# A change to a kernel

A Trainium2 kernel in raw Bass. Each change is traced through the code before it is run; then its result is given, and at the end why.

## The inputs

From the reference program:

~~~python
kernel_name = 'mk_xattn_ffn_d4_seqx_r4_e9e46a'
~~~

The reference program's inputs, by name, type and shape:

~~~text
x: float32 [16, 112, 256]
ctx_1024: float32 [16, 375, 256]
mask_BxS_ik0: int32 [16, 112]
mask_1xSxS2_ff0: float32 [1, 112, 375]
L0_xattn_wq: float32 [256, 256]
L0_xattn_wk: float32 [256, 256]
L0_xattn_wv: float32 [256, 256]
L0_xattn_wo: float32 [256, 256]
L0_xattn_bq: float32 [256]
L0_xattn_bk: float32 [256]
L0_xattn_bv: float32 [256]
L0_xattn_bo: float32 [256]
L0_ffn_Wg: float32 [256, 8]
L0_ffn_W1: float32 [8, 256, 1024]
L0_ffn_b1: float32 [8, 1024]
L0_ffn_W2: float32 [8, 1024, 256]
L0_ffn_b2: float32 [8, 256]
L1_xattn_kernel_q: float32 [1, 1, 256, 256]
L1_xattn_kernel_k: float32 [1, 1, 256, 256]
L1_xattn_kernel_v: float32 [1, 1, 256, 256]
L1_xattn_bias_q: float32 [256]
L1_xattn_bias_k: float32 [256]
L1_xattn_bias_v: float32 [256]
L1_ffn_ln1_g: float32 [256]
L1_ffn_ln1_b: float32 [256]
L1_ffn_Wqkv: float32 [256, 768]
L1_ffn_Wproj: float32 [256, 256]
L1_ffn_ln2_g: float32 [256]
L1_ffn_ln2_b: float32 [256]
L1_ffn_Wgate: float32 [256, 8]
L1_ffn_W1: float32 [8, 256, 1024]
L1_ffn_b1: float32 [8, 1024]
L1_ffn_W2: float32 [8, 1024, 256]
L1_ffn_b2: float32 [8, 256]
L2_xattn_Wq: float32 [256, 1024]
L2_xattn_Wk: float32 [256, 1024]
L2_xattn_Wv: float32 [256, 1024]
L2_xattn_Wo: float32 [1024, 256]
L2_ffn_w_gate: float32 [256, 8]
L2_ffn_b_gate: float32 [8]
L2_ffn_W1: float32 [8, 256, 1024]
L2_ffn_b1: float32 [8, 1024]
L2_ffn_W2: float32 [8, 1024, 256]
L2_ffn_b2: float32 [8, 256]
L3_xattn_W_Query: float32 [256, 1024]
L3_xattn_W_Key: float32 [256, 1024]
L3_xattn_W_Value: float32 [256, 1024]
L3_xattn_W_Output: float32 [1024, 256]
L3_xattn_B_Query: float32 [1024]
L3_xattn_B_Key: float32 [1024]
L3_xattn_B_Value: float32 [1024]
L3_xattn_B_Output: float32 [256]
L3_ffn_router_w: float32 [16, 256]
L3_ffn_router_bias: float32 [16]
L3_ffn_up_proj: float32 [16, 256, 128]
L3_ffn_gate_proj: float32 [16, 256, 128]
L3_ffn_down_proj: float32 [16, 128, 256]
L3_ffn_sh_gate: float32 [256, 256]
L3_ffn_sh_up: float32 [256, 256]
L3_ffn_sh_down: float32 [256, 256]
~~~

## The kernel

This version passes the check below. Parts that the changes do not touch are left out, as marked.

~~~python
from contextlib import ExitStack
import concourse.bass as bass
from concourse import mybir
# ... lines 4 to 9 stand in the diff
B, T, D = 16, 112, 256
S, SJ, J = 375, 125, 3
P = 128
DC = D // P
H = 16
# ... lines 15 to 21 stand in the diff
    def at(self, n):
        return n + self.start
    def stage_over(self, n):
        self.start += n
class Batch:
    def __init__(self, i, k):
        self.n = 2 * i + k
        self.half = i + k // 2
        self.par = k % 2
        self.i, self.k = i, k
    def __add__(self, d):
        return Batch(self.i, self.k + d)
def before(b, h, d):
    return (b, h - d) if h >= d else (b + -1, h - d + H)
class Core:
    def __init__(self, nc, ctx):
        self.nc, self.ctx, self.counters = nc, ctx, {}
        self.bank = [ctx.enter_context(nc.psum_tensor(f"bank{i}", [P, HALF], F32)) for i in range(8)]
    def keep(self, name, shape, dt=F32):
        return self.ctx.enter_context(self.nc.sbuf_tensor(name, shape, dt))
    def counter(self, name):
        if name not in self.counters:
            start = 0 if name in BY_POOL_DMA else CREDIT
            self.counters[name] = Counter(self.ctx.enter_context(self.nc.semaphore(name)), start)
        return self.counters[name]
def load_start(nc, core, x_in, ident_in):
    loaded = core.counter("start_loaded")
    with nc.Block() as block:
        @block.gpsimd
        def _(pool):
            for s in core.counters.values():
                if s.start:
                    pool.sem_inc(s.sem, s.start)
            pool.memset(core.neg_half[:, :], -0.5)
            pool.memset(core.ones[:, :], 1.0)
            pool.memset(core.h_all[:, :, :], 0.0).then_inc(core.filled_sem, 1)
        @block.sync
        def _(sp):
            sp.dma_start(core.ident[:, :], ident_in).then_inc(core.start_sem, 16)
            sp.dma_start(core.x[:, :, :], x_in.rearrange("b t d -> t b d")).then_inc(core.start_sem, 16)
            sp.wait_ge(core.filled_sem, 1)
            for r in range(core.slots_in.shape[0] // (B * T)):
# ... lines 64 to 69 stand in the diff
        @block.sync
        def _(sp):
            sp.dma_start(out.rearrange("b t d -> t b d"), core.x[:, :, :]).then_inc(stored.sem, 16)
            sp.wait_ge(stored.sem, stored.at(16))
def cross_attention(nc, core, name, ctx_in, w, dh, mask=None):
# ... lines 75 to 82 left out
    G = min(H, HALF // dh)
# ... lines 84 to 99 left out
    with ctx:
        def sb(n, shape, dt=F32):
            return ctx.enter_context(nc.sbuf_tensor(f"{name}_{n}", shape, dt))
# ... lines 103 to 111 left out
        probs = [sb(f"probs{i}", [T, S]) for i in range(2)]
        probsT = [sb(f"probsT{i}", [SJ, J, T]) for i in range(2)]
        negmax = [sb(f"negmax{i}", [T, H]) for i in range(2)]
# ... lines 115 to 121 left out
        if mask:
            steps = sb("steps", [T, B], I32)
            stepsf = sb("stepsf", [T, B])
            upto = sb("upto", [T, T])
# ... lines 126 to 133 stand in the diff
        rstd_ready = core.counter("rstd_ready")
        normed_ready = core.counter("normed_ready")
        scored = core.counter("scored")
        maxed = core.counter("maxed")
        exped = core.counter("exped")
# ... lines 139 to 141 left out
        o_ready = core.counter("o_ready")
        setup_done = core.counter("setup_done")
        cums = core.counter("cums")
        made = {c: core.counter(f"made_{c}") for c in "LQKVOY"}
        taken = {c: core.counter(f"taken_{c}") for c in "LQKVOY"}
        nweights = 4 + (4 if biased else 0) + (4 if mask else 0)
        psS, psT, psO, ring = core.bank[0:2], core.bank[2:4], core.bank[4:6], core.bank[6:8]
# ... lines 149 to 194 left out
        with nc.Block() as block:
            @block.sync
            def _(sp):
# ... lines 198 to 202 left out
                if mask:
                    sp.dma_start(steps[:, :], mask["steps"]).then_inc(weights.sem, 16)
                    sp.dma_start(upto[:, :], mask["upto"]).then_inc(weights.sem, 16)
                    sp.dma_start(keys[:, :], mask["keys"].partition_broadcast(T)).then_inc(weights.sem, 16)
                    sp.dma_start(headmask[:, :], mask["headmask"]).then_inc(weights.sem, 16)
# ... lines 208 to 212 left out
                with sp.Fori(0, (B - 2) // 2) as i:
                    for k in (2, 3):
                        b = Batch(i, k)
                        sp.wait_ge(made["V"].sem, made["V"].at(count("V%d" % (NV - 1), b + -2)))
                        load(b)
            @block.tensor
            def _(pe):
                def piece(p, b, slot):
                    at, prior = slot
                    if prior:
                        kind = prior[0]
                        pe.wait_ge(taken[kind[0]].sem, taken[kind[0]].at(count(kind, prior[1])))
# ... lines 225 to 228 left out
                    elif p[0] == "Q":
                        pe.wait_ge(taken["L"].sem, taken["L"].at(count("L1", b)))
# ... lines 231 to 247 left out
                    elif p[0] == "O":
                        pe.wait_ge(o_ready.sem, o_ready.at(NG * b.n + NG))
# ... lines 250 to 261 left out
                    ins.then_inc(made[p[0]].sem, 1)
                def scores(b, h):
# ... lines 264 to 266 left out
                    if EC > 2:
                        at = h * dh % P
                        pe.matmul(psS[h % 2][0:T, 0:S], q[b.par][at:at + dh, h * dh // P, :],
# ... lines 270 to 277 stand in the diff
                        ins = pe.transpose(psT[h % 2][0:SJ, j * T:(j + 1) * T],
                                           probs[h % 2][:, j * SJ:(j + 1) * SJ], core.ident[0:T, 0:T])
                    ins.then_inc(turned.sem, 1)
                def values(b, h):
                    pe.wait_ge(probsT_ready.sem, probsT_ready.at(H * b.n + h + 1))
                    if h == 0:
                        pe.wait_ge(taken["V"].sem, taken["V"].at(NV * b.n + NV))
                    if h % G == 0:
                        pe.wait_ge(o_ready.sem, o_ready.at(NG * b.n + h // G - 1))
# ... lines 287 to 291 left out
                def heads(b, b_first, b_last):
# ... lines 293 to 302 left out
                def first(b):
                    where = first_slots()
                    for p in first_pieces:
                        at, prior = where[p]
# ... lines 307 to 327 left out
            def _(act):
                act.preload_act_table(ACT.Exp)
                act.wait_ge(weights.sem, weights.at(16 * nweights))
                def take(p, b, at):
# ... lines 332 to 334 left out
                    act.wait_ge(made[p[0]].sem, made[p[0]].at(count(p, b)))
# ... lines 336 to 345 left out
                    else:
# ... lines 347 to 351 left out
                        else:
                            ins = act.activation(oT[:, cs[0]:cs[-1] + 1, :],
                                                 bank[:, 0:len(cs) * T].rearrange("p (c t) -> p c t", t=T), ACT.Copy)
                    ins.then_inc(taken[p[0]].sem, 1)
                def heads(b, b_first, b_last):
                    where = slots(b_first)
# ... lines 358 to 364 stand in the diff
                            take(p, b + d, where[p][0] if not b_last else tails.index(p) % 2)
# ... lines 366 to 375 left out
            def _(pool):
# ... lines 377 to 386 left out
            def _(dve):
                def x_of(b):
                    return core.x[:, bass.ds(b.n, 1), :].rearrange("t a d -> t (a d)")
                def normalise_start(b):
# ... lines 391 to 394 left out
                    dve.tensor_scalar(stats[:, 8:9], stats[:, 7:8], 1e-5, None, ALU.add).then_inc(var_ready.sem, 1)
                def normalise_end(b):
                    dve.wait_ge(rstd_ready.sem, rstd_ready.at(b.n + 1))
                    dve.tensor_scalar(normed[:, :], x_of(b), stats[:, 6:7], stats[:, 9:10], ALU.subtract, ALU.mult)\
# ... lines 399 to 406 stand in the diff
                        return
                    dve.wait_ge(made[p[0]].sem, made[p[0]].at(count(p, b)))
                    if p[0] == "Y":
# ... lines 410 to 422 left out
                    else:
                        HC = P // dh
                        for c in range(EC):
                            ins = dve.scalar_tensor_tensor(
                                out=q[b.par][:, c * HC:(c + 1) * HC, :],
                                in0=bank[:, c * T:(c + 1) * T].unsqueeze(1).broadcast_to([P, HC, T]),
                                scalar=bq[:, c:c + 1], in1=headmask[:, :].unsqueeze(2).broadcast_to([P, HC, T]),
                                op0=ALU.add, op1=ALU.mult)
# ... lines 431 to 444 stand in the diff
                                    psT[h % 2][0:SJ, 0:J * T].rearrange("p (j t) -> p j t", t=T))\
                        .then_inc(probsT_ready.sem, 1)
                def divide(b, g):
                    dve.wait_ge(pv_done.sem, pv_done.at(H * b.n + (g + 1) * G))
# ... lines 449 to 451 left out
                    dve.tensor_tensor(o[:, g * G * dh:(g + 1) * G * dh].rearrange("t (h e) -> t h e", e=dh),
                                      bank[0:T, 0:G * dh].rearrange("t (h e) -> t h e", e=dh),
                                      inverse[:, g * G:(g + 1) * G].unsqueeze(2).broadcast_to([T, G, dh]),
                                      ALU.mult).then_inc(o_ready.sem, 1)
                def heads(b, b_first, b_last):
# ... lines 457 to 464 stand in the diff
                        if h == 1 and not b_last:
                            normalise_start(b + 1)
                        if h == 3 and not b_first:
# ... lines 468 to 473 stand in the diff
                            take(p, b + d, where[p][0] if not b_last else tails.index(p) % 2)
# ... lines 475 to 480 stand in the diff
                def tail(b):
                    take_probsT(b, H - 1)
# ... lines 483 to 489 left out
                if mask:
                    dve.tensor_copy(stepsf[:, :], steps[:, :]).then_inc(setup_done.sem, 1)
                    dve.wait_ge(cums.sem, cums.at(1))
                    dve.tensor_copy(last_key[:, :], psS[0][0:T, 0:B]).then_inc(setup_done.sem, 1)
# ... lines 494 to 500 left out
        for s in (scored, maxed, exped, turned, probsT_ready, pv_done):
# ... lines 502 to 507 stand in the diff
            made[c].stage_over(B * per_batch[c])
            taken[c].stage_over(B * per_batch[c])
def normalise_start(dve, stats, src, var_ready):
# ... lines 511 to 514 left out
    dve.tensor_scalar(stats[:, 8:9], stats[:, 7:8], 1e-5, None, ALU.add).then_inc(var_ready.sem, 1)
# ... lines 516 to 521 left out
def route(nc, core, name, w, E, topk, how, tile):
# ... lines 523 to 530 left out
    with ctx:
        def sb(n, shape, dt=F32):
            return ctx.enter_context(nc.sbuf_tensor(f"{name}_route_{n}", shape, dt))
# ... lines 534 to 563 left out
        to_exp, exped = core.counter("maxed"), core.counter("exped")
# ... lines 565 to 583 left out
        with nc.Block() as block:
            @block.sync
            def _(sp):
                for dst, s in loads:
                    sp.dma_start(dst[tuple([slice(None)] * len(dst.shape))], s).then_inc(weights.sem, 16)
            @block.gpsimd
            def _(pool):
# ... lines 591 to 604 left out
            def _(pe):
# ... lines 606 to 627 left out
            def _(act):
# ... lines 629 to 642 left out
            def _(dve):
# ... lines 644 to 791 left out
        def sb(n, shape, dt=F32):
            return ctx.enter_context(nc.sbuf_tensor(f"{name}_{n}", shape, dt))
# ... lines 794 to 859 left out
                def turn(t):
                    pe.wait_ge(x_here[t.par].sem, x_here[t.par].at(16 * t.half + 16))
                    pe.wait_ge(xT_taken.sem, xT_taken.at(t.n))
                    for k in range(DC):
                        for c in range(CH):
                            ins = pe.transpose(psX[k][:, c * CW:(c + 1) * CW], xs[t.par][:, c, k * P:(k + 1) * P],
                                               core.ident[0:CW, 0:CW])
                    ins.then_inc(xT_made.sem, 1)
# ... lines 868 to 956 left out
def dense_experts(nc, core, name, w, NE):
# ... lines 958 to 960 left out
    with ctx:
        def sb(n, shape, dt=F32):
            return ctx.enter_context(nc.sbuf_tensor(f"{name}_{n}", shape, dt))
# ... lines 964 to 974 left out
        with nc.Block() as block:
            @block.sync
            def _(sp):
# ... lines 978 to 991 left out
            def _(pe):
# ... lines 993 to 1021 left out
            def _(act):
                act.preload_act_table(ACT.Silu)
                def body(e):
                    for g in range(NG):
                        act.wait_ge(g_made.sem, g_made.at(NG * e.n + (g + 1)))
                        act.wait_ge(u_taken.sem, u_taken.at(NG * e.n + (g - 1)))
                        act.activation(silu[g % 2][:, :], psG[g % 2][:, 0:GT], ACT.Silu).then_inc(g_taken.sem, 1)
                pair_loop(act, body, NE)
            @block.vector
            def _(dve):
# ... lines 1032 to 1036 left out
                def add(e, g):
                    for c in range(GB):
                        b = GB * g + c
                        dve.wait_ge(y_made.sem, y_made.at(B * e.n + (b + 1)))
                        dve.scalar_tensor_tensor(out=core.x[:, b, :], in0=psY[c][0:T, 0:D],
                                                 scalar=comb[e.par][:, b:b + 1], in1=core.x[:, b, :],
                                                 op0=ALU.mult, op1=ALU.add).then_inc(y_taken.sem, 1)
# ... lines 1044 to 1059 left out
def relu_attention(nc, core, name, ctx_in, w):
    scale = float(D) ** -0.5
    ctx = ExitStack()
    with ctx:
        def sb(n, shape, dt=F32):
            return ctx.enter_context(nc.sbuf_tensor(f"{name}_{n}", shape, dt))
# ... lines 1066 to 1081 left out
        scored = core.counter("scored")
        mixed = core.counter("probsT_ready")
        made = {c: core.counter(f"made_{c}") for c in "LQKVY"}
        taken = {c: core.counter(f"taken_{c}") for c in "LQKVY"}
        loads = [(wq, w["wq"]), (wk, w["wk"]), (wv, w["wv"]), (bq, w["bq"]), (bk, w["bk"]), (bv, w["bv"]),
                 (maskT, w["maskT"])]
        psL, psQ, psK, psV, psS, psY = (core.bank[0], core.bank[1], core.bank[2:4], core.bank[4:6], core.bank[6],
# ... lines 1089 to 1096 left out
        with nc.Block() as block:
            @block.sync
            def _(sp):
# ... lines 1100 to 1112 left out
            def _(pool):
                with pool.Fori(0, B) as i:
                    pool.wait_ge(var_ready.sem, var_ready.at(i + 1))
                    pool.tensor_tensor(stats[:, 9:10], stats[:, 8:9], core.neg_half[0:T, :], ALU.pow)\
                        .then_inc(rstd_ready.sem, 1)
            @block.tensor
            def _(pe):
                pe.wait_ge(weights.sem, weights.at(16 * len(loads)))
                def keys(b):
# ... lines 1122 to 1132 left out
                    ins.then_inc(made["L"].sem, 1)
                def queries_end(b):
                    pe.wait_ge(taken["L"].sem, taken["L"].at(b.n + 1))
# ... lines 1136 to 1141 left out
                def values(b, j):
                    pe.wait_ge(taken["V"].sem, taken["V"].at(J * b.n + (j - 1)))
                    for k in range(DC):
                        pe.matmul(psV[(b.par * J + j) % 2][0:SJ, 0:D], ctxT[b.par][:, k, j * SJ:(j + 1) * SJ],
                                  wv[:, k, :], start=(k == 0), stop=False)
                    pe.matmul(psV[(b.par * J + j) % 2][0:SJ, 0:D], core.ones[0:1, 0:SJ], bv[0:1, :],
                              start=False, stop=True).then_inc(made["V"].sem, 1)
# ... lines 1149 to 1154 left out
                def heads(b, last):
# ... lines 1156 to 1171 left out
                    pe.wait_ge(taken["Y"].sem, taken["Y"].at(b.n))
# ... lines 1173 to 1175 left out
                    ins.then_inc(made["Y"].sem, 1)
                run(pe, first, heads)
            @block.scalar
            def _(act):
                act.preload_act_table(ACT.Relu)
                act.wait_ge(weights.sem, weights.at(16 * len(loads)))
                def take(b):
# ... lines 1183 to 1186 left out
                    act.wait_ge(made["L"].sem, made["L"].at(b.n + 1))
                    act.activation(hT[:, :, :], psL[:, 0:DC * T].rearrange("p (k t) -> p k t", t=T), ACT.Copy)\
                        .then_inc(taken["L"].sem, 1)
                def take_values(b, j):
                    act.wait_ge(made["V"].sem, made["V"].at(J * b.n + (j + 1)))
                    act.activation(v[b.par][:, j, :], psV[(b.par * J + j) % 2][0:SJ, 0:D], ACT.Relu)\
                        .then_inc(taken["V"].sem, 1)
                def take_queries(b):
                    act.wait_ge(made["Q"].sem, made["Q"].at(b.n + 1))
                    for c in range(DC):
                        ins = act.activation(q[b.par][:, c, :], psQ[:, c * T:(c + 1) * T], ACT.Relu, bias=bq[:, c:c + 1])
                    ins.then_inc(taken["Q"].sem, 1)
# ... lines 1199 to 1203 left out
                def heads(b, last):
                    if not last:
                        take(b + 1)
                        take_values(b + 1, 0)
                        take_queries(b + 1)
                        take_values(b + 1, 1)
                        take_values(b + 1, 2)
                run(act, first, heads)
            @block.vector
            def _(dve):
                dve.wait_ge(weights.sem, weights.at(16 * len(loads)))
                def normalise_end(b):
                    dve.wait_ge(rstd_ready.sem, rstd_ready.at(b.n + 1))
                    dve.tensor_scalar(normed[:, :], batch_row(core.x, b), stats[:, 6:7], stats[:, 9:10],
                                      ALU.subtract, ALU.mult).then_inc(normed_ready.sem, 1)
# ... lines 1219 to 1221 left out
                def heads(b, last):
                    if not last:
                        normalise_start(dve, stats, batch_row(core.x, b + 1), var_ready)
                    dve.wait_ge(scored.sem, scored.at(b.n + 1))
# ... lines 1226 to 1232 left out
                    dve.wait_ge(made["Y"].sem, made["Y"].at(b.n + 1))
                    dve.scalar_tensor_tensor(out=batch_row(core.x, b), in0=psY[0:T, 0:D], scalar=0.0,
                                             in1=batch_row(core.x, b), op0=ALU.max, op1=ALU.add)\
                        .then_inc(taken["Y"].sem, 1)
# ... lines 1237 to 1245 left out
def self_attention(nc, core, name, w):
    HG, G = 4, 4
    ctx = ExitStack()
    with ctx:
        def sb(n, shape, dt=F32):
            return ctx.enter_context(nc.sbuf_tensor(f"{name}_{n}", shape, dt))
        wqkv, wo = sb("wqkv", [P, DC, 3 * D]), sb("wo", [P, DC, D])
        gain, shift = sb("gain", [P, DC]), sb("shift", [P, DC])
        cos, sin, causal = sb("cos", [T, 16]), sb("sin", [T, 16]), sb("causal", [T, T])
        headmask = sb("headmask", [P, 8])
        stats = sb("stats", [T, 16])
# ... lines 1257 to 1272 stand in the diff
        normed_ready = core.counter("normed_ready")
        scored, maxed = core.counter("scored"), core.counter("maxed")
        exped, turned = core.counter("exped"), core.counter("turned")
        probsT_ready, pv_done = core.counter("probsT_ready"), core.counter("pv_done")
        o_ready = core.counter("o_ready")
        qk_made, rope_done = core.counter("qkv_made"), core.counter("rope_done")
        r_made = core.counter("made_K")
        keys_ready, q_ready = core.counter("taken_K"), core.counter("taken_Q")
        made = {c: core.counter(f"made_{c}") for c in "LVOY"}
        taken = {c: core.counter(f"taken_{c}") for c in "LVOY"}
        loads = [(wqkv, w["wqkv"]), (wo, w["wo"]), (gain, w["g"]), (shift, w["b"]), (cos, w["cos"]), (sin, w["sin"]),
                 (causal, w["causal"]), (headmask, w["headmask"])]
        psL, psQK, psV, psR = core.bank[0], core.bank[1], core.bank[2], core.bank[3]
# ... lines 1286 to 1298 stand in the diff
                for dst, s in loads:
                    sp.dma_start(dst[tuple([slice(None)] * len(dst.shape))], s).then_inc(weights.sem, 16)
            @block.gpsimd
            def _(pool):
                with pool.Fori(0, 2 * B) as i:
                    pool.wait_ge(var_ready.sem, var_ready.at(i + 1))
                    pool.tensor_tensor(stats[:, 9:10], stats[:, 8:9], core.neg_half[0:T, :], ALU.pow)\
                        .then_inc(rstd_ready.sem, 1)
            @block.tensor
            def _(pe):
                pe.wait_ge(weights.sem, weights.at(16 * len(loads)))
                def turn_tokens(b, before_):
                    pe.wait_ge(normed_ready.sem, normed_ready.at(b.n + 1))
                    if before_:
                        pe.wait_ge(taken["O"].sem, taken["O"].at(b.n - 2))
                    pe.wait_ge(taken["L"].sem, taken["L"].at(b.n))
# ... lines 1315 to 1327 stand in the diff
                                        start=(k == 0), stop=(k == DC - 1))
                    ins.then_inc(made["V"].sem, 1)
                def turn_rotated(b, before_):
                    pe.wait_ge(rope_done.sem, rope_done.at(b.n + 1))
                    if before_:
                        pe.wait_ge(taken["Y"].sem, taken["Y"].at(b.n - 1))
                    for c in range(2 * DC):
                        ins = pe.transpose(psR[:, c * T:(c + 1) * T],
                                           turned_q[:, c * 8:(c + 1) * 8, :].rearrange("t h e -> t (h e)"),
                                           core.ident[0:T, 0:T])
                    ins.then_inc(r_made.sem, 1)
                def scores(b, g):
# ... lines 1340 to 1347 stand in the diff
                        ins = pe.transpose(psT[0:T, h * T:(h + 1) * T], probs[g % 2][:, h, :], core.ident[0:T, 0:T])
                    ins.then_inc(turned.sem, 1)
                def values(b, g):
# ... lines 1351 to 1356 stand in the diff
                                        start=True, stop=True)
                    ins.then_inc(pv_done.sem, 1)
                def turn_outputs(b, after):
                    pe.wait_ge(o_ready.sem, o_ready.at(b.n + 1))
                    if after:
                        pe.wait_ge(taken["L"].sem, taken["L"].at(b.n + 3))
                    for c in range(DC):
                        ins = pe.transpose(psL[:, (2 + c) * T:(3 + c) * T], o[:, c * P:(c + 1) * P], core.ident[0:T, 0:T])
# ... lines 1365 to 1400 stand in the diff
            @block.scalar
            def _(act):
                act.preload_act_table(ACT.Exp)
                act.wait_ge(weights.sem, weights.at(16 * len(loads)))
                def take_tokens(b):
                    act.wait_ge(made["L"].sem, made["L"].at(b.n + 1))
                    for k in range(DC):
                        ins = act.activation(hT[:, k, :], psL[:, k * T:(k + 1) * T], ACT.Identity,
                                             bias=shift[:, k:k + 1], scale=gain[:, k:k + 1])
                    ins.then_inc(taken["L"].sem, 1)
                def take_values(b):
                    act.wait_ge(made["V"].sem, made["V"].at(b.n + 1))
# ... lines 1413 to 1419 stand in the diff
                    act.activation(oT[:, :, :], psL[:, 2 * T:4 * T].rearrange("p (c t) -> p c t", t=T), ACT.Copy)\
                        .then_inc(taken["O"].sem, 1)
                def exps(b, g):
# ... lines 1423 to 1429 stand in the diff
                    act.wait_ge(turned.sem, turned.at(HG * b.n + (g + 1)))
# ... lines 1431 to 1461 stand in the diff
                def norm_1(b):
                    normalise_start(dve, stats, batch_row(core.x, b), var_ready)
                def norm_2(b):
                    y = batch_row(core.y, b)
                    normalised(b, 1, y, batch_row(core.x, b))
                    dve.drain()
                    normalise_start(dve, stats, y, var_ready)
                def norm_3(b):
                    normalised(b, 2, normed[:, :], batch_row(core.y, b)).then_inc(normed_ready.sem, 1)
                def rotate(b):
# ... lines 1472 to 1479 left out
                    dve.tensor_tensor(turned_q[:, :, :], turned_q[:, :, :], turned_by[:, :, :], ALU.add)\
                        .then_inc(rope_done.sem, 1)
                def spread_keys(b):
# ... lines 1483 to 1498 stand in the diff
                    dve.reciprocal(inverse[:, :], sums[b.par][:, :])
                    dve.drain()
                    dve.tensor_tensor(o[:, :].rearrange("t (h e) -> t h e", e=16),
                                      psO[0:T, 0:D].rearrange("t (h e) -> t h e", e=16),
                                      inverse[:, :].unsqueeze(2).broadcast_to([T, H, 16]), ALU.mult)\
                        .then_inc(o_ready.sem, 1)
                def add(b):
                    dve.wait_ge(made["Y"].sem, made["Y"].at(b.n + 1))
                    y, x = batch_row(core.y, b), batch_row(core.x, b)
                    dve.tensor_tensor(y, psR[0:T, 0:D], y, ALU.add).then_inc(taken["Y"].sem, 1)
# ... lines 1509 to 1545 stand in the diff
            s.stage_over(B)
        for s in (scored, maxed, exped, turned, probsT_ready, pv_done):
            s.stage_over(HG * B)
def decoder(nc, a, out):
    with ExitStack() as ctx:
        core = Core(nc, ctx)
# ... lines 1552 to 1557 stand in the diff
        core.gate = core.keep("gate", [T, 2, B])
        core.slot_in, core.slot_out = core.keep("slot_in", [T, 2, B], U32), core.keep("slot_out", [T, 2, B], U32)
        core.eid = core.keep("eid", [1, 32], I32)
        core.y = core.keep("y", [T, B, D])
        core.hT_all = core.keep("hT_all", [P, DC, B * T])
        core.comb = core.keep("comb", [T, B, 18])
        core.filled_sem = ctx.enter_context(nc.semaphore("filled_sem"))
        core.zeroed_sem = ctx.enter_context(nc.semaphore("zeroed_sem"))
        core.slots_in = nc.dram_tensor("slots_in", [4 * B * T, D], F32, kind="Internal").ap()
        core.slots_out = nc.dram_tensor("slots_out", [TILES["L0"] * TILE, D], F32, kind="Internal").ap()
        core.consts, core.tiles = a, TILES
# ... lines 1569 to 1582 left out
SIGNALS = (["start_loaded", "stored", "weights", "ctx_here0", "ctx_here1", "var_ready", "rstd_ready", "normed_ready",
# ... lines 1584 to 1590 stand in the diff
    l3 = {n: a["L3_" + n] for n in ("wq", "wk", "wv", "wo", "bq", "bk", "bv", "bo")}
    m = {n: a[n] for n in ("steps", "upto", "keys", "headmask")}
# ... lines 1593 to 1694 left out
~~~

## The check

Each version is built for the chip and then run in the instruction-level simulator with its race detector on. The run must end, and the outputs must be finite and agree with the reference within bounds. A version can fail by a data race, a semaphore race, a deadlock, NaN or inf, wrong values, a read of memory that it has not written, or a refusal by the build. The simulator fills memory that was never written with NaN and refuses most reads of bytes that still belong to an earlier tile. The race detector takes semaphore waits and drains, with what follows from them, as order. Queue order serves between TensorE's matmuls and transposes, except in the row-tile case below; on another engine it does not order a compute instruction's write after an earlier compute instruction's read, whatever the distance. It also counts as data races, when nothing orders them, two engines on one PSUM bank and 32-partition quadrant, reads included; two matmuls from different row tiles of one tiling mode into one bank and quadrant; and two Pool instructions in which different Q7 cores both read or both write the same 16 partitions, the cores being counted from each operand's start partition. A wait on an engine's compute instruction covers its earlier compute instructions. Most reads of SBUF or PSUM bytes last written under another tensor's name are refused, padding included.

## Change 1, to the kernel above

~~~diff
--- before.py
+++ after.py
@@ -4,6 +4,7 @@
 F32 = mybir.dt.float32
 I32 = mybir.dt.int32
 U32 = mybir.dt.uint32
+BF16 = mybir.dt.bfloat16
 ALU = mybir.AluOpType
 ACT = mybir.ActivationFunctionType
 AX = mybir.AxisListType.X
@@ -15,7 +16,7 @@
 HALF = 512
 CREDIT = 64
 NEG = -1e30
-LAYERS = 99
+LAYERS = 4
 class Counter:
     def __init__(self, sem, start):
         self.sem, self.start = sem, start
@@ -64,6 +65,10 @@
                 sp.dma_start(core.slots_in[r * B * T:(r + 1) * B * T, :].rearrange("(t b) d -> t b d", b=B),
                              core.h_all[:, :, :]).then_inc(core.zeroed_sem, 16)
             sp.wait_ge(core.start_sem, 32)
+        @block.vector
+        def _(dve):
+            dve.wait_ge(core.start_sem, 32)
+            dve.tensor_copy(core.ident_b[:, :], core.ident[:, :])
 def store_end(nc, core, out):
     stored = core.counter("stored")
     with nc.Block() as block:
@@ -126,8 +131,8 @@
             last_key = sb("last_key", [T, B])
             keys = sb("keys", [T, S])
             headmask = sb("headmask", [P, P // dh])
-            barred = [sb(f"barred{i}", [T, S]) for i in range(2)]
-            masked = [sb(f"masked{i}", [T, S]) for i in range(2)]
+            barred = [sb(f"barred{i}", [T, S], BF16) for i in range(2)]
+            barred_ready = core.counter("barred_ready")
         weights = core.counter("weights")
         ctx_here = [core.counter(f"ctx_here{i}") for i in range(2)]
         var_ready = core.counter("var_ready")
@@ -270,8 +275,12 @@
                                   kT[b.par][at:at + dh, h * dh // P, :], start=True, stop=True)\
                             .then_inc(scored.sem, 1)
                     else:
+                        if h == 0:
+                            pe.wait_ge(barred_ready.sem, barred_ready.at(b.n + 1))
+                        pe.matmul(psS[h % 2][0:T, 0:S], core.ident_b[0:T, 0:T], barred[b.par][:, :],
+                                  start=True, stop=False)
                         pe.matmul(psS[h % 2][0:T, 0:S], q[b.par][:, h, :], kT[b.par][:, h * dh // P, :],
-                                  start=True, stop=True).then_inc(scored.sem, 1)
+                                  start=False, stop=True).then_inc(scored.sem, 1)
                 def turn(b, h):
                     pe.wait_ge(exped.sem, exped.at(H * b.n + h + 1))
                     for j in range(J):
@@ -358,7 +367,7 @@
                     tails = [p for p in every if p[0] in "OY"]
                     for h in range(H):
                         act.wait_ge(maxed.sem, maxed.at(H * b.n + h + 1))
-                        act.activation(probs[h % 2][:, :], masked[h % 2][:, :] if mask else psS[h % 2][0:T, 0:S],
+                        act.activation(probs[h % 2][:, :], psS[h % 2][0:T, 0:S],
                                        ACT.Exp, bias=negmax[b.par][:, h:h + 1],
                                        accum_out=sums[b.par][:, h:h + 1]).then_inc(exped.sem, 1)
                         for p, d in pieces_at(h, b_first, b_last):
@@ -399,8 +408,7 @@
                         .then_inc(normed_ready.sem, 1)
                 def bar(b):
                     dve.tensor_scalar(barred[b.par][:, :], keys[:, :], last_key[:, bass.ds(b.n, 1)], NEG,
-                                      ALU.is_gt, ALU.mult)
-                    dve.drain()
+                                      ALU.is_gt, ALU.mult).then_inc(barred_ready.sem, 1)
                 def take(p, b, at):
                     bank, m = ring[at], int(p[1])
                     if p[0] not in "YQ":
@@ -431,14 +439,8 @@
                     ins.then_inc(taken[p[0]].sem, 1)
                 def head_max(b, h):
                     dve.wait_ge(scored.sem, scored.at(H * b.n + h + 1))
-                    if mask:
-                        dve.tensor_tensor(masked[h % 2][:, :], psS[h % 2][0:T, 0:S], barred[b.par][:, :], ALU.add)
-                        dve.drain()
-                        dve.tensor_reduce(negmax[b.par][:, h:h + 1], masked[h % 2][:, :], AX, ALU.max,
-                                          negate=True).then_inc(maxed.sem, 1)
-                    else:
-                        dve.tensor_reduce(negmax[b.par][:, h:h + 1], psS[h % 2][0:T, 0:S], AX, ALU.max,
-                                          negate=True).then_inc(maxed.sem, 1)
+                    dve.tensor_reduce(negmax[b.par][:, h:h + 1], psS[h % 2][0:T, 0:S], AX, ALU.max,
+                                      negate=True).then_inc(maxed.sem, 1)
                 def take_probsT(b, h):
                     dve.wait_ge(turned.sem, turned.at(H * b.n + h + 1))
                     dve.tensor_copy(probsT[h % 2][:, :, :],
@@ -457,8 +459,6 @@
                     where = slots(b_first)
                     tails = [p for p in every if p[0] in "OY"]
                     for h in range(H):
-                        if h == 0 and mask:
-                            bar(b)
                         head_max(b, h)
                         if not (b_first and h < 1):
                             take_probsT(*before(b, h, 1))
@@ -468,6 +468,8 @@
                             divide(b + -1, NG - 1)
                         if h == 4 and not b_last:
                             normalise_end(b + 1)
+                        if h == 6 and mask and not b_last:
+                            bar(b + 1)
                         if NG == 2 and h == 11:
                             divide(b, 0)
                         for p, d in pieces_at(h, b_first, b_last):
@@ -475,6 +477,8 @@
                 def first(b):
                     normalise_start(b)
                     normalise_end(b)
+                    if mask:
+                        bar(b)
                     where = first_slots()
                     for p in first_pieces:
                         take(p, b, where[p][0])
@@ -502,6 +506,7 @@
             s.stage_over(B * H)
         o_ready.stage_over(B * NG)
         if mask:
+            barred_ready.stage_over(B)
             setup_done.stage_over(2)
             cums.stage_over(1)
         for c in "LQKVOY":
@@ -1257,16 +1262,17 @@
         normed = sb("normed", [T, D])
         hT = sb("hT", [P, DC, T])
         turned_by, turned_q = sb("turned_by", [T, 2 * H, 16]), sb("turned_q", [T, 2 * H, 16])
-        qT = sb("qT", [P, DC, T])
-        keys = sb("keys", [P, H, T])
+        qT = [sb(f"qT{i}", [P, DC, T]) for i in range(2)]
+        keys = [sb(f"keys{i}", [P, H, T]) for i in range(2)]
+        causal_b = sb("causal_b", [T, T], BF16)
         v = [sb(f"v{i}", [T, D]) for i in range(2)]
-        masked = [sb(f"masked{i}", [T, G, T]) for i in range(2)]
         probs = [sb(f"probs{i}", [T, G, T]) for i in range(2)]
         probsT = [sb(f"probsT{i}", [T, G, T]) for i in range(2)]
         negmax = [sb(f"negmax{i}", [T, H]) for i in range(2)]
         sums = [sb(f"sums{i}", [T, H]) for i in range(2)]
         inverse = sb("inverse", [T, H])
         o, oT = sb("o", [T, D]), sb("oT", [P, DC, T])
+        mask_ready = core.counter("barred_ready")
         weights = core.counter("weights")
         var_ready = core.counter("var_ready")
         rstd_ready = core.counter("rstd_ready")
@@ -1286,13 +1292,12 @@
         psS, psT, psO = core.bank[4:6], core.bank[6], core.bank[7]
         def run(engine, first, heads):
             first()
-            heads(Batch(0, 0), False, True, True)
+            heads(Batch(0, 0), False, True, True, True)
             with engine.Fori(0, (B - 4) // 2) as i:
-                heads(Batch(i, 1), True, True, True)
-                heads(Batch(i, 2), True, True, True)
-            heads(Batch(0, B - 3), True, True, True)
-            heads(Batch(0, B - 2), True, True, False)
-            heads(Batch(0, B - 1), True, False, False)
+                heads(Batch(i, 1), True, True, True, True)
+                heads(Batch(i, 2), True, True, True, True)
+            for n in range(B - 3, B):
+                heads(Batch(0, n), True, n + 1 < B, n + 2 < B, n + 3 < B)
         with nc.Block() as block:
             @block.sync
             def _(sp):
@@ -1315,13 +1320,14 @@
                     for k in range(DC):
                         ins = pe.transpose(psL[:, k * T:(k + 1) * T], normed[:, k * P:(k + 1) * P], core.ident[0:T, 0:T])
                     ins.then_inc(made["L"].sem, 1)
-                def project(b):
+                def project_qk(b):
                     pe.wait_ge(taken["L"].sem, taken["L"].at(b.n + 1))
                     pe.wait_ge(rope_done.sem, rope_done.at(b.n))
                     for k in range(DC):
                         ins = pe.matmul(psQK[0:T, 0:2 * D], hT[:, k, :], wqkv[:, k, 0:2 * D],
                                         start=(k == 0), stop=(k == DC - 1))
                     ins.then_inc(qk_made.sem, 1)
+                def project_v(b):
                     pe.wait_ge(taken["V"].sem, taken["V"].at(b.n))
                     for k in range(DC):
                         ins = pe.matmul(psV[0:T, 0:D], hT[:, k, :], wqkv[:, k, 2 * D:3 * D],
@@ -1340,8 +1346,11 @@
                     if g == 0:
                         pe.wait_ge(q_ready.sem, q_ready.at(b.n + 1))
                         pe.wait_ge(keys_ready.sem, keys_ready.at(b.n + 1))
-                    pe.matmul(psS[g % 2][0:T, 0:G * T], qT[:, g // 2, :], keys[:, G * g:G * g + G, :],
-                              start=True, stop=True).then_inc(scored.sem, 1)
+                    pe.wait_ge(exped.sem, exped.at(HG * b.n + (g - 1)))
+                    pe.matmul(psS[g % 2][0:T, 0:G * T], core.ident_b[0:T, 0:T],
+                              causal_b[:, :].unsqueeze(1).broadcast_to([T, G, T]), start=True, stop=False)
+                    pe.matmul(psS[g % 2][0:T, 0:G * T], qT[b.par][:, g // 2, :], keys[b.par][:, G * g:G * g + G, :],
+                              start=False, stop=True).then_inc(scored.sem, 1)
                 def turn(b, g):
                     pe.wait_ge(exped.sem, exped.at(HG * b.n + (g + 1)))
                     for h in range(G):
@@ -1351,6 +1360,7 @@
                     pe.wait_ge(probsT_ready.sem, probsT_ready.at(HG * b.n + (g + 1)))
                     if g == 0:
                         pe.wait_ge(taken["V"].sem, taken["V"].at(b.n + 1))
+                        pe.wait_ge(o_ready.sem, o_ready.at(b.n))
                     for h in range(G):
                         at = (G * g + h) * 16
                         ins = pe.matmul(psO[0:T, at:at + 16], probsT[g % 2][:, h, :], v[b.par][:, at:at + 16],
@@ -1365,36 +1375,49 @@
                     ins.then_inc(made["O"].sem, 1)
                 def output(b):
                     pe.wait_ge(taken["O"].sem, taken["O"].at(b.n + 1))
+                    pe.wait_ge(taken["Y"].sem, taken["Y"].at(b.n))
                     for c in range(DC):
                         ins = pe.matmul(psR[0:T, 0:D], oT[:, c, :], wo[:, c, :], start=(c == 0), stop=(c == DC - 1))
                     ins.then_inc(made["Y"].sem, 1)
                 def first():
-                    turn_tokens(Batch(0, 0), False)
-                    project(Batch(0, 0))
-                    turn_rotated(Batch(0, 0), False)
-                def heads(b, prior, after, after2):
+                    pe.wait_ge(mask_ready.sem, mask_ready.at(1))
+                    b = Batch(0, 0)
+                    turn_tokens(b, False)
+                    project_qk(b)
+                    project_v(b)
+                    turn_tokens(b + 1, False)
+                    turn_rotated(b, False)
+                    project_qk(b + 1)
+                    project_v(b + 1)
                     scores(b, 0)
+                    scores(b, 1)
+                def heads(b, prior, after, after2, after3):
+                    scores(b, 2)
+                    turn(b, 0)
                     if after:
-                        turn_tokens(b + 1, prior)
-                    scores(b, 1)
-                    turn(b, 0)
+                        turn_rotated(b + 1, prior)
+                    values(b, 0)
                     if prior:
                         turn_outputs(b + -1, after)
-                    values(b, 0)
+                    scores(b, 3)
+                    turn(b, 1)
+                    if after2:
+                        turn_tokens(b + 2, prior)
+                    values(b, 1)
                     if after:
-                        project(b + 1)
-                    scores(b, 2)
-                    turn(b, 1)
+                        scores(b + 1, 0)
+                    turn(b, 2)
+                    if after2:
+                        project_qk(b + 2)
+                    values(b, 2)
+                    if after:
+                        scores(b + 1, 1)
+                    turn(b, 3)
                     if prior:
                         output(b + -1)
-                    values(b, 1)
-                    scores(b, 3)
-                    turn(b, 2)
-                    values(b, 2)
-                    if after:
-                        turn_rotated(b + 1, prior)
-                    turn(b, 3)
                     values(b, 3)
+                    if after2:
+                        project_v(b + 2)
                 run(pe, first, heads)
                 turn_outputs(Batch(0, B - 1), None)
                 output(Batch(0, B - 1))
@@ -1413,7 +1436,7 @@
                     act.activation(v[b.par][:, :], psV[0:T, 0:D], ACT.Copy).then_inc(taken["V"].sem, 1)
                 def take_queries(b):
                     act.wait_ge(r_made.sem, r_made.at(b.n + 1))
-                    act.activation(qT[:, :, :], psR[:, 0:DC * T].rearrange("p (c t) -> p c t", t=T), ACT.Copy)\
+                    act.activation(qT[b.par][:, :, :], psR[:, 0:DC * T].rearrange("p (c t) -> p c t", t=T), ACT.Copy)\
                         .then_inc(q_ready.sem, 1)
                 def take_outputs(b):
                     act.wait_ge(made["O"].sem, made["O"].at(b.n + 1))
@@ -1423,7 +1446,7 @@
                     act.wait_ge(maxed.sem, maxed.at(HG * b.n + (g + 1)))
                     for h in range(G):
                         at = G * g + h
-                        ins = act.activation(probs[g % 2][:, h, :], masked[g % 2][:, h, :], ACT.Exp,
+                        ins = act.activation(probs[g % 2][:, h, :], psS[g % 2][0:T, h * T:(h + 1) * T], ACT.Exp,
                                              bias=negmax[b.par][:, at:at + 1], accum_out=sums[b.par][:, at:at + 1])
                     ins.then_inc(exped.sem, 1)
                 def take_probsT(b, g):
@@ -1431,31 +1454,39 @@
                     act.activation(probsT[g % 2][:, :, :], psT[0:T, 0:G * T].rearrange("p (h t) -> p h t", t=T),
                                    ACT.Copy).then_inc(probsT_ready.sem, 1)
                 def first():
-                    take_tokens(Batch(0, 0))
-                    take_values(Batch(0, 0))
-                    take_queries(Batch(0, 0))
-                def heads(b, prior, after, after2):
+                    b = Batch(0, 0)
+                    take_tokens(b)
+                    take_values(b)
+                    take_tokens(b + 1)
+                    take_queries(b)
+                    take_values(b + 1)
                     exps(b, 0)
+                    exps(b, 1)
+                def heads(b, prior, after, after2, after3):
+                    take_probsT(b, 0)
+                    exps(b, 2)
                     if after:
-                        take_tokens(b + 1)
-                    exps(b, 1)
-                    take_probsT(b, 0)
+                        take_queries(b + 1)
+                    take_probsT(b, 1)
                     if prior:
                         take_outputs(b + -1)
-                    if after:
-                        take_values(b + 1)
-                    exps(b, 2)
-                    take_probsT(b, 1)
                     exps(b, 3)
+                    if after2:
+                        take_tokens(b + 2)
                     take_probsT(b, 2)
                     if after:
-                        take_queries(b + 1)
+                        exps(b + 1, 0)
                     take_probsT(b, 3)
+                    if after:
+                        exps(b + 1, 1)
+                    if after2:
+                        take_values(b + 2)
                 run(act, first, heads)
                 take_outputs(Batch(0, B - 1))
             @block.vector
             def _(dve):
                 dve.wait_ge(weights.sem, weights.at(16 * len(loads)))
+                dve.tensor_copy(causal_b[:, :], causal[:, :]).then_inc(mask_ready.sem, 1)
                 def normalised(b, n, dst, src):
                     dve.wait_ge(rstd_ready.sem, rstd_ready.at(2 * b.n + n))
                     return dve.tensor_scalar(dst, src, stats[:, 6:7], stats[:, 9:10], ALU.subtract, ALU.mult)
@@ -1483,16 +1514,14 @@
                     dve.wait_ge(r_made.sem, r_made.at(b.n + 1))
                     dve.wait_ge(q_ready.sem, q_ready.at(b.n + 1))
                     for c in range(DC):
-                        ins = dve.tensor_tensor(keys[:, 8 * c:8 * c + 8, :],
+                        ins = dve.tensor_tensor(keys[b.par][:, 8 * c:8 * c + 8, :],
                                                 psR[:, (DC + c) * T:(DC + c + 1) * T].unsqueeze(1).broadcast_to([P, 8, T]),
                                                 headmask[:, :].unsqueeze(2).broadcast_to([P, 8, T]), ALU.mult)
                     ins.then_inc(keys_ready.sem, 1)
                 def group_max(b, g):
                     dve.wait_ge(scored.sem, scored.at(HG * b.n + (g + 1)))
-                    dve.tensor_tensor(masked[g % 2][:, :, :], psS[g % 2][0:T, 0:G * T].rearrange("p (h t) -> p h t", t=T),
-                                      causal[:, :].unsqueeze(1).broadcast_to([T, G, T]), ALU.add)
-                    dve.drain()
-                    dve.tensor_reduce(negmax[b.par][:, G * g:G * g + G], masked[g % 2][:, :, :], AX, ALU.max,
+                    dve.tensor_reduce(negmax[b.par][:, G * g:G * g + G],
+                                      psS[g % 2][0:T, 0:G * T].rearrange("p (h t) -> p h t", t=T), AX, ALU.max,
                                       negate=True).then_inc(maxed.sem, 1)
                 def divide(b):
                     dve.wait_ge(pv_done.sem, pv_done.at(HG * b.n + HG))
@@ -1509,37 +1538,47 @@
                     dve.drain()
                     dve.tensor_tensor(x, x, y, ALU.add)
                 def first():
-                    for b in (Batch(0, 0), Batch(0, 1)):
-                        norm_1(b)
-                        norm_2(b)
-                        if b.n == 1:
-                            dve.wait_ge(made["L"].sem, made["L"].at(1))
-                        norm_3(b)
-                    rotate(Batch(0, 0))
-                    spread_keys(Batch(0, 0))
-                def heads(b, prior, after, after2):
+                    b = Batch(0, 0)
+                    norm_1(b)
+                    norm_2(b)
+                    norm_3(b)
+                    norm_1(b + 1)
+                    norm_2(b + 1)
+                    dve.wait_ge(made["L"].sem, made["L"].at(1))
+                    norm_3(b + 1)
+                    rotate(b)
+                    spread_keys(b)
+                    rotate(b + 1)
                     group_max(b, 0)
+                    group_max(b, 1)
+                    norm_1(b + 2)
+                    norm_2(b + 2)
+                def heads(b, prior, after, after2, after3):
                     if prior:
                         divide(b + -1)
-                    group_max(b, 1)
-                    if after:
-                        rotate(b + 1)
                     group_max(b, 2)
-                    if prior:
-                        add(b + -1)
-                    if after2:
-                        norm_1(b + 2)
-                    group_max(b, 3)
-                    if after2:
-                        norm_2(b + 2)
                     if after:
                         spread_keys(b + 1)
                     if after2:
                         norm_3(b + 2)
+                    group_max(b, 3)
+                    if after3:
+                        norm_1(b + 3)
+                    if after:
+                        group_max(b + 1, 0)
+                    if after2:
+                        rotate(b + 2)
+                    if after:
+                        group_max(b + 1, 1)
+                    if after3:
+                        norm_2(b + 3)
+                    if prior:
+                        add(b + -1)
                 run(dve, first, heads)
                 divide(Batch(0, B - 1))
                 add(Batch(0, B - 1))
         weights.stage_over(16 * len(loads))
+        mask_ready.stage_over(1)
         for s in (var_ready, rstd_ready):
             s.stage_over(2 * B)
         for s in (normed_ready, o_ready, qk_made, rope_done, r_made, keys_ready, q_ready, *made.values(), *taken.values()):
@@ -1552,6 +1591,7 @@
         core.start_sem = ctx.enter_context(nc.semaphore("start_sem"))
         core.x = core.keep("x", [T, B, D])
         core.ident = core.keep("ident", [P, P])
+        core.ident_b = core.keep("ident_b", [P, P], BF16)
         core.neg_half = core.keep("neg_half", [P, 1])
         core.ones = core.keep("ones", [P, P])
         core.h_all = core.keep("h_all", [T, B, D])
@@ -1584,7 +1624,7 @@
             "scored", "maxed", "exped", "turned", "probsT_ready", "pv_done", "o_ready", "setup_done", "cums",
             "kept_copy", "scattered", "w_here0", "w_here1", "y_stored0", "y_stored1"]
            + [f"{m}_{c}" for m in ("made", "taken") for c in "LQKVOYGH"] + [f"gathered{r}" for r in range(8)]
-           + ["qkv_made", "rope_done"])
+           + ["qkv_made", "rope_done", "barred_ready"])
 def STAGES(nc, core, a):
     l0 = {n: a["L0_" + n] for n in ("wq", "wk", "wv", "wo", "bq", "bk", "bv", "bo")}
     l2 = {n: a["L2_" + n] for n in ("wq", "wk", "wv", "wo")}
~~~

### Trace

1. Hunks in order.
- `BF16` is added, and `LAYERS` goes from 99 to 4.
- `load_start` gains a vector body writing `ident_b` after `start_sem` 32.
- `cross_attention`: `barred` becomes bf16, `masked` goes, and counter `barred_ready` is added. `scores` gets a bias matmul into `psS`, the exp reads `psS`, `bar` increments instead of draining, and `head_max` reduces `psS`. `bar` moves to `first` and h == 6. `stage_over(B)` is added.
- `self_attention`: `qT` and `keys` are doubled, `causal_b` is added, `masked` goes, and `mask_ready` is added. `run` gets `after3`, and `project` is split. `scores` waits on `exped` and adds a bias matmul, `values` waits on `o_ready`, and `output` waits on `taken["Y"]`. The schedules of PE, ACT and DVE are rewritten.
- `core.ident_b` and the signal name are added.

2. `ident_b`. DVE waits `core.start_sem` 32, the sum of two DMAs of 16, so `ident` has landed. The copy carries no increment, and its readers sit in later Blocks. The final store reads `core.x` in its own Block with no wait on a compute engine, so the printed code leans on the Block end for order; its internals are not printed. Nothing here contradicts that.

3. Operands of the bias matmul. `ident_b[0:T, 0:T]` is [112,112] and `barred` is [112,375], both bf16. The output is fp32 in one bank, 375 ≤ 512 columns. It has `start=True`, and the fp32 matmul after it has `start=False`. By the Trainium skill's PSUM page, the first clears and sets the written bits and the second adds. In self-attention the moving operand is 4·112 = 448 columns, also one bank. Both operands are legal.

4. Is `barred` produced and protected? `first` makes batch 0, and h == 6 makes b+1 for b = 0..14. That gives 16 increments, equal to `stage_over(B)`. Rewriting `barred[par]` for b+1 needs scores(b-1,15) done. DVE at h = 6 has waited `scored` 16b+7, which covers it. `last_key` is written before `first`, and the wait on `rstd_ready` in `normalise_end` follows a later DVE increment through Pool. Both directions are ordered.

5. Can `psS` in the cross stage be overwritten under the new exp read? Lines 264 to 266 and the PE head loop are left out. The unmasked form already reads `psS` in the exp under this same function. No printed line shows a conflict, and this point stays partly unseen.

6. Self-attention buffers, middle batch b. PE order in `heads`: sc(b,2), turn 0, turn_rotated(b+1), val 0, turn_outputs(b-1), sc(b,3), turn 1, turn_tokens(b+2), val 1, sc(b+1,0), turn 2, project_qk(b+2), val 2, sc(b+1,1), turn 3, output(b-1), val 3, project_v(b+2).
`psS`: sc(b,g) waits `exped` 4b+g-1, so group g-2 has been read. For sc(0,0) that is -1 relative, met by the credit.
`psT`: each `values` waits `probsT_ready` before the next `turn`.
`psO`: `values(b,0)` waits `o_ready.at(b.n)`, so divide(b-1) has read it.
`sums[par]`: ex(b+1,0) waits `maxed` of gm(b+1,0), which DVE issues after divide(b-1).

7. `normed`, `hT` and `psL`. norm_3(b+2) follows spread_keys(b+1), which waits `r_made` b+2, later on PE than turn_tokens(b+1). take_tokens(b+2) waits `made["L"]` b+3, later than project_v(b+1). turn_tokens(b+2) waits `taken["O"]` b; turn_outputs(b-1) is already issued, and ACT reaches that take after turn 1. turn_outputs(b-1) waits `taken["L"]` b+2, from take_tokens(b+1) in the previous heads. All of these can be met, as long as turn_rotated(b+1) passes.

8. `psR` holds both the rotated transposes and the Y output. Has the wait in `turn_rotated` kept its meaning under the new order? The function has no hunk, so it still reads:
`pe.wait_ge(rope_done.sem, rope_done.at(b.n + 1))`
`if before_: pe.wait_ge(taken["Y"].sem, taken["Y"].at(b.n - 1))`.
Called as `turn_rotated(b + 1, prior)`, it waits `taken["Y"]` ≥ b, meaning adds 0..b-1 are complete. Before the change `output(b + -1)` stood ahead of this call in `heads(b)`. Now it stands after `turn(b, 3)`, far behind.

9. First trips by hand, relative to the stage's start.
- `first`: turn_rotated(0, False) has no Y wait.
- heads(0): `prior` is False, so turn_rotated(1, False) has no Y wait, and no output is issued. PE finishes, and `taken["Y"]` stays 0.
- heads(1), from the Fori with i = 0: `prior` is True. PE issues sc(1,2) and turn(1,0), then turn_rotated(2, True), which waits `taken["Y"].at(2 - 1)`, value 1.

10. Who can raise it to 1? The only increment is in `add`: `dve.tensor_tensor(y, psR[0:T, 0:D], y, ALU.add).then_inc(taken["Y"].sem, 1)`. add(0) comes last in DVE's heads(1) and starts with `made["Y"].at(1)`. That is incremented by PE's output(0), which lies behind the waiting turn_rotated(2, True) on the same queue. DVE does not even get that far: divide(0) and gm(1,2) pass, then spread_keys(2) waits `r_made` 3, which turn_rotated(2) was to supply. ACT takes probsT(1,0), runs ex(1,2), then stops in take_queries(2) on the same `r_made` 3.

11. Could a surplus from an earlier stage satisfy it? Each counter's start advances by the stage's own count: cross-attention adds `B * per_batch[c]` to `taken[c]`. The credit of 64 is inside `start`, so it gives no slack at +1. In-stage increments before this point are zero, so the value is start + 0 against start + 1.

12. Does the stage run with `LAYERS = 4`? Its use is in left-out lines. The kernel name has `d4` and the parameters are named L0 to L3, so four layers would keep L1, the self-attention. If it cut stages instead, the outputs would be wrong, which is a weaker possibility.

13. Space. Self-attention adds 896 + 7168 + 224 bytes and drops 3584, plus 256 for `ident_b`. That is small growth; no full total can be formed.

14. Weighing. The cross-attention change holds on the printed lines. The self-attention reorder places `output(b-1)` behind a `turn_rotated(b+1)` that still demands its result be added. The cycle PE → DVE `add(0)` → PE `output(0)` exists on every schedule, first met in heads(1). The forecast is that the simulator stops in a deadlock.

Verdict before the run: it deadlocks (chance of passing: 3 in 100).

### Result

The version deadlocked.

~~~text
DeadlockException: Deadlock detected!
simulate(): machine quiescent with 15 timeline(s) still parked — deadlock:
  Core 0: DVE waits for PE, PE waits for DVE.
  The program has branches, so an instruction said to be still to come may never run.
  Core 0: DVE is stuck at I-4756 (RegisterAlu, just before kernel.py:1517): made_K (Sem128) is 130 and must be >= 131. PE I-3894 (Matmult, kernel.py:1341) would add 1, but comes 3 instructions after I-3891, where PE is stuck; 3 more instructions would add to it.
  Core 0: PE is stuck at I-3891 (Matmult, kernel.py:1341): taken_Y (Sem139) is 154 and must be >= 155. DVE I-4828 (TensorTensor, kernel.py:1537) would add 1, but comes 35 instructions after I-4756, where DVE is stuck; 37 more instructions would add to it.
  Core 0: SP is stuck at I-5006 (EventSemaph
~~~

## Trying a fix

Steps 8 to 10 found this. PE is stuck in turn_rotated(2, True) with taken_Y 154, needing 155 from add(0); DVE is stuck in spread_keys(2) with made_K 130, needing 131. The wait must ask only for adds whose output is already queued: b.n - 2.

~~~diff
--- before.py
+++ after.py
@@ -1337,5 +1337,5 @@
                     pe.wait_ge(rope_done.sem, rope_done.at(b.n + 1))
                     if before_:
-                        pe.wait_ge(taken["Y"].sem, taken["Y"].at(b.n - 1))
+                        pe.wait_ge(taken["Y"].sem, taken["Y"].at(b.n - 2))
                     for c in range(2 * DC):
                         ins = pe.transpose(psR[:, c * T:(c + 1) * T],
~~~

In heads(b) the call now waits for adds 0 to b-2. output(b-2) was queued in heads(b-1), and no later write of Y to psR precedes the call, so psR stays protected. output(b-1) follows scores(b+1, 0), whose q_ready and keys_ready waits cover both readers of the rotated transposes. No count or space changes. The main risk is a second fault that the deadlock hid, likely in left-out lines. Chance of passing: 87 in 100.

The patched version gave wrong values.

~~~text
output 0 (16, 112, 256): relative error 9.088e-01 (under 2e-2 is asked for); farthest at (10, 87, 137): 185.8076171875 for 5308.21826171875
~~~

### A second try, on top of the first

The run ends, so the deadlock is gone and a fault that it hid now shows. Output 0 has relative error 9.088e-01; at (10, 87, 137) it is 185.8076171875 for 5308.21826171875. Recounted from the printed self-attention lines, the normalisation counts, buffer parities, bias matmuls and sums keep their values, and a lost mask would hardly remove most of the output. What remains is the change of LAYERS from 99 to 4. Its use is in left-out lines; likely it slices the list of stages, and each of the four layers has an attention and an expert stage. Then 4 keeps the early self-attention, which the first message showed running, and drops later stages that add to core.x. The repair has to let every stage run: the value 99 did so in the passing version.

~~~diff
--- before.py
+++ after.py
@@ -17,5 +17,5 @@
 CREDIT = 64
 NEG = -1e30
-LAYERS = 4
+LAYERS = 99
 class Counter:
     def __init__(self, sem, start):
~~~

With 99 every stage of the passing version runs again, which closes the gap if the missing residual terms made it. The new risk is in the stages cut so far and so untested: part of the cross-attention's code stands in left-out lines. Against the passing version, space grows little. The reading of LAYERS is an inference, though the size of the error supports it. Chance of passing: 83 in 100.

The patched version passed the check.

The run confirms both edits together; the patched version was not run on a chip. The lower count cures the deadlock: it still protects `psR` and adds no order. The two last runs differ only in `LAYERS`, so 4 caused the wrong values. How it is used, and that each layer has two stages, was guessed from left-out lines and stays unproven. The change gives up only its `LAYERS` line, and no other place to mend shows.

## Why change 1 failed

The deciding rule is the code's: a wait must not stand ahead of its own cause in one queue. Before the change, `output(b + -1)` stood ahead of `turn_rotated(b + 1, prior)` in `heads(b)`, so the count of adds 0 to b-1 could be met. The skill's hang page lists an unsatisfiable set of semaphore waits as a cause of hangs, so a chip would hang too (not run).

The second fault has a plainer rule: a constant that bounds how much of the program is built can end a run cleanly with the wrong outputs. No wait or race check sees it; only the comparison with the reference does. That `LAYERS` is such a constant, and that 4 drops later stages, is likely but not shown, because the lines that use it are left out.

The trace in hindsight. The forecast was right. Steps 8 to 10 decided it, naming the moved `output(b-1)`, the old wait and the first stuck call in heads(1). Step 5 rested on left-out lines of the cross-attention PE loop, and step 2 on the unprinted end of a Block. Step 12 guessed about `LAYERS`: it preferred the reading in which 4 is harmless and named wrong outputs as the weaker possibility. The stuck places lie in `self_attention`, so that stage ran with 4, but the second run gave wrong values, so the weaker possibility deserved more weight. The patched version keeps the `psS` reads by exp that step 5 left open, and it met no fault there.

To carry over. When a reordered pipeline moves a producer such as `output(b-1)` behind another call on the same engine, recompute the count in every wait of that call, including functions that the diff does not touch, for the first trip on which the wait is active. Account as well for a changed constant such as `LAYERS`: a deadlock can hide the wrong values it brings.
